# Linear-attention layer followed by a routed mixture-of-experts feed-forward with norms

A Trainium2 kernel in raw Bass, and a series of changes to it. Each change is traced through the code, then its result is given.

The kernel walks tiles of 128 tokens through three phases, `step1` for linear attention, `step2` for the shared feed-forward and the expert choice per group of four tiles, and `step3` for the expert matmuls on rows sorted by expert. Each engine has its own instruction stream in an `nc.Block()`, and buffers in SBUF and the eight PSUM banks are reused in two or four slots. Counting semaphores order the engines, for example `s_s` from the matmuls to the Vector engine and `s_chain` back. Chains of dependent Vector steps use a `Series`, whose `done` raises a semaphore by one and whose `wait` asks for everything counted so far from a base. In `slot_steps` such a series gives every token its row in `sorted_rows`, carrying `taken`, `room` and `shift` from group to group in two slots.

## The inputs

The reference program's inputs, by name, type and shape:

~~~text
L0_attn_x: float32 [16, 256, 128]
L0_attn_mask: int32 [4, 256]
L0_attn_Wq: float32 [128, 128]
L0_attn_bq: float32 [128]
L0_attn_Wk: float32 [128, 128]
L0_attn_bk: float32 [128]
L0_attn_Wv: float32 [128, 128]
L0_attn_bv: float32 [128]
L0_attn_Wo: float32 [128, 128]
L0_attn_bo: float32 [128]
L0_ffn_w_router: float32 [16, 128]
L0_ffn_gate_up_proj: float32 [16, 128, 512]
L0_ffn_down_proj: float32 [16, 256, 128]
L0_ffn_w_gate: float32 [256, 128]
L0_ffn_w_up: float32 [256, 128]
L0_ffn_w_down: float32 [128, 256]
~~~

## The kernel

This version passes the check below. Parts that the changes do not touch are left out, as marked.

~~~python
from contextlib import ExitStack
import concourse.bass as bass
from concourse import mybir
F32 = mybir.dt.float32
BF16 = mybir.dt.bfloat16
I32 = mybir.dt.int32
U32 = mybir.dt.uint32
ALU = mybir.AluOpType
ACT = mybir.ActivationFunctionType
AX = mybir.AxisListType.X
P = 128
EPS = 1e-5
EPS_DEN = 1e-6
RSQRT_MAGIC = float(0x5F3759DF)
def live(index, count):
    return not isinstance(index, int) or 0 <= index < count
def at_least(eng, sem, count):
    if not isinstance(count, int) or count > 0:
        eng.wait_ge(sem, count)
def run_steps(eng, body, first, lo, hi, last, unroll, ring):
    assert (hi - lo) % unroll == 0 and unroll % ring == 0
    for s in range(first, lo):
        body(s, s % ring)
    with eng.Fori(0, (hi - lo) // unroll) as i:
        for s in range(lo, lo + unroll):
            body(i * unroll + s, s % ring)
    for s in range(hi, last):
        body(s, s % ring)
def run_quads(eng, body, first, lo, hi, last):
    assert (hi - lo) % 2 == 0
    for q in range(first, lo):
        for k in range(4):
            body(q, k)
    with eng.Fori(0, (hi - lo) // 2) as i:
        for q in range(lo, lo + 2):
            for k in range(4):
                body(i * 2 + q, k)
    for q in range(hi, last):
        for k in range(4):
            body(q, k)
def tiles(first, count=1):
    return bass.ds(first, count) if not isinstance(first, int) else slice(first, first + count)
def flat(ap):
    return ap.rearrange("p a b -> p (a b)")
class Series:
    def __init__(self, eng, sem, base):
        self.eng, self.sem, self.count = eng, sem, base
    def done(self, ins):
        ins.then_inc(self.sem, 1)
        self.count = self.count + 1
    def wait(self):
        at_least(self.eng, self.sem, self.count)
def rstd_steps(nc, series, st, width, scratch, rs, nm):
    mean_even, sq_even, mean_odd, sq_odd = st[1], st[2], st[4], st[5]
    ve, y, t, mean2 = scratch
    tensor, scalar, fused = nc.vector.tensor_tensor, nc.vector.tensor_scalar, nc.vector.scalar_tensor_tensor
    series.wait()
    yield series.done(tensor(t, mean_even, mean_odd, ALU.subtract))
    yield series.done(tensor(ve, sq_even, sq_odd, ALU.add))
    yield series.done(tensor(mean2, mean_even, mean_odd, ALU.add))
    series.wait()
    yield series.done(scalar(ve, ve, 1.0 / width, EPS, ALU.mult, ALU.add))
    yield series.done(fused(out=t, in0=t, scalar=0.25, in1=t, op0=ALU.mult, op1=ALU.mult))
    series.wait()
    yield series.done(tensor(ve, ve, t, ALU.add))
    series.wait()
    yield series.done(scalar(t.bitcast(I32), ve.bitcast(I32), 1, None, ALU.logical_shift_right))
    series.wait()
    yield series.done(scalar(y.bitcast(I32), t.bitcast(I32), -1.0, RSQRT_MAGIC, ALU.mult, ALU.add))
    for k in range(3):
        series.wait()
        yield series.done(tensor(t, y, y, ALU.mult))
        series.wait()
        yield series.done(fused(out=t, in0=t, scalar=-0.5, in1=ve, op0=ALU.mult, op1=ALU.mult))
        series.wait()
        yield series.done(fused(out=rs if k == 2 else y, in0=t, scalar=1.5, in1=y, op0=ALU.add, op1=ALU.mult))
    series.wait()
    yield fused(out=nm, in0=mean2, scalar=-0.5, in1=rs, op0=ALU.mult, op1=ALU.mult)
RSTD_STEPS = 17
ALLOC_STEPS = 17
def finish(steps):
    for ins in steps:
        pass
    return ins
def build(nc, x, wq, wk, wv, wo, bq, bk, bv, bo, w_router_t, gate_up, down, w_gate_t, w_up_t, w_down_t, out):
    B, S, D = x.shape
    NH = 16
    HD = D // NH
    E = w_router_t.shape[1]
    F = w_gate_t.shape[1]
    FC = F // P
    NTOK = B * S
    NT = NTOK // P
    TPB = S // P
    ST = (NTOK + E * (P - 1)) // P
    GT = 4
    NG = NT // GT
    QUADS = -(-ST // 4)
    GD = GT * D
    KVW = NH * HD * HD
    CW = D + NH
    assert D == P and TPB == 2 and NT % GT == 0
    RW = 2 * D + 4
    SCALE, SHIFT, TOKEN = 2 * D, 2 * D + 1, 2 * D + 2
    x_dram = x.rearrange("b s d -> (b s) d").rearrange("(t p) d -> p t d", p=P)
    out_rows = out.rearrange("b s d -> (b s) d")
    sorted_rows = nc.dram_tensor("sorted_rows", (ST * P, RW), F32, kind="Internal").ap()
    sorted_tiles = sorted_rows.rearrange("(j p) d -> p j d", p=P)
    cleared_rows = sorted_rows.rearrange("(p j) d -> p j d", p=P)
    with ExitStack() as ctx:
        def sb(name, shape, dt=F32):
            return ctx.enter_context(nc.sbuf_tensor(name, shape, dt))
        def sem(name):
            return ctx.enter_context(nc.semaphore(name))
# ... lines 115 to 166 left out
        scratch2 = sb("scratch2", [P, 4, 2, GT])
        ya = sb("ya", [P, 2, GD])
        xm = sb("xm", [P, 2, GD])
        xmT = sb("xmT", [P, 2, GD])
        silu_g = sb("silu_g", [P, FC, GD])
        hT = sb("hT", [P, FC, GD])
        top = sb("top", [P, 2, GT])
        first_top = sb("first_top", [P, GT])
        is_top = sb("is_top", [P, GT, E])
        chosen = sb("chosen", [P, 2, GT, E], BF16)
        half_tanh = sb("half_tanh", [P, GT])
        score = sb("score", [P, 2, GT])
        taken = sb("taken", [P, 2, E])
        room = sb("room", [P, 2, E])
        shift = sb("shift", [P, 2, E])
        need = sb("need", [P, E], I32)
        given = sb("given", [P, E])
        shift_new = sb("shift_new", [P, E])
        shift_gain = sb("shift_gain", [P, E])
        room_left = sb("room_left", [P, E])
        shift_taken = sb("shift_taken", [P, E])
        moved = sb("moved", [P, E])
        in_new = sb("in_new", [P, GT, E])
        slot_of = sb("slot_of", [P, GT, E])
        slot = sb("slot", [P, GT])
        slot_i = sb("slot_i", [P, NT], I32)
        all_ends = sb("all_ends", [P, NG + 1, E])
        passed = sb("passed", [P, NG, E])
        tile_rank = sb("tile_rank", [P, 1])
        tile_expert = sb("tile_expert", [1, P], I32)
        xs = sb("xs", [P, 2, D])
        xsT = sb("xsT", [P, 2, D])
        w_now = sb("w_now", [P, 2, 2 * F])
        silu_e = sb("silu_e", [P, 2, F])
        hT_e = sb("hT_e", [P, 2, F])
        stats3 = sb("stats3", [P, 4, 6])
        scratch3 = sb("scratch3", [P, 4, 4])
        rstd3 = sb("rstd3", [P, 4])
        nmean3 = sb("nmean3", [P, 4])
        yn = sb("yn", [P, 4, D])
        token_i = sb("token_i", [P, ST], I32)
        pair = [ctx.enter_context(nc.psum_tensor(f"banks{2 * i}", [P, 1024], F32)) for i in range(4)]
        bank = [pair[i // 2][:, 512 * (i % 2):512 * (i % 2 + 1)] for i in range(8)]
        CHUNKS = [(0, 4), (4, 12), (12, NT)]
        s_x = [sem(f"x_loaded{i}") for i in range(len(CHUNKS))]
        s_w = sem("attention_weights_loaded")
        s_bias = sem("bias_loaded")
        s_w2 = sem("ffn_weights_loaded")
        s_wexp = sem("expert_weights_loaded")
        s_iota = sem("indices_written")
        s_const = sem("constants_written")
        s_zero = sem("zeros_written")
        s_cleared = sem("sorted_rows_cleared")
        s_setup = sem("setup_steps")
        s_bias_series = sem("bias_and_mask_steps")
        s_bias_rows = sem("bias_rows_written")
        s_norm1 = sem("norm1_ready")
        s_xn = sem("xn_ready")
# ... lines 225 to 279 left out
        s_de = sem("expert_down")
        s_sum = sem("ffn_summed")
        s_stats3 = sem("ffn_stats_ready")
        s_series3 = sem("norm_steps3")
        s_yn = sem("ffn_normed")
        s_fin = sem("output_ready")
        s_fin_last = sem("last_outputs_ready")
        s_out = sem("output_stored")
        CH = 7
        Z_READ, S_READ = [2, 1], [4, 3]
        SN = RSTD_STEPS + 1
        EXTRA, MAINS_FROM = 3, 11
        SQ = RSTD_STEPS + 1
        ADDED_BY_POOL = 4 * (QUADS - 2)
        ps_qkv = [bank[0], bank[1]]
        ps_s = [pair[1], pair[2]]
        ps_xT, ps_o = bank[6], bank[7]
        ps_t2, ps_r, ps_y2, ps_rank = bank[6], bank[0], bank[1], bank[7]
        ps_g, ps_u = [bank[2], bank[3]], [bank[4], bank[5]]
        ps_gue, ps_ye, ps_xs = [bank[2], bank[3]], [bank[0], bank[1]], bank[6]
        ps_turn = bank[5]
        block = ctx.enter_context(nc.Block())
        @block.sync
        def _(sp):
            for c, (t0, t1) in enumerate(CHUNKS):
                sp.dma_start(rows[:, t0:t1, 0:D], x_dram[:, t0:t1, :]).then_inc(s_x[c], 16)
                if c == 0:
                    for n, w in enumerate((wq, wk, wv)):
                        sp.dma_start(w_qkv[:, n * D:(n + 1) * D], w).then_inc(s_w, 16)
                    sp.dma_start(w_o[:], wo).then_inc(s_w, 16)
            sp.dma_start(w_r[:], w_router_t).then_inc(s_w2, 16)
# ... lines 311 to 334 left out
        def _(pool):
# ... lines 336 to 339 left out
            nc.gpsimd.iota(head_start[:, 0:D].rearrange("p (h d) -> p h d", h=NH), [[HD, NH], [0, HD]], 0, 0, **whole)
            nc.gpsimd.iota(head_start[:, D:CW], [[HD, NH]], 0, 0, **whole).then_inc(s_iota, 1)
            nc.gpsimd.iota(row_start[:], [[0, 1]], 0, P, **whole).then_inc(s_iota, 1)
            nc.gpsimd.memset(rows[:, NT:ST, :], 0.0).then_inc(s_zero, 1)
            nc.gpsimd.iota(rows[:, 0:NT, TOKEN], [[-P, NT]], NTOK, -1, **whole)
            nc.gpsimd.memset(rows[:, 0:NT, TOKEN + 1], 0.0)
            def step1(t, u):
                pool.wait_ge(s_elu, 2 * (t + 1))
                at_least(pool, s_att, t - 3)
                nc.gpsimd.tensor_tensor(qk[:, u, :], ex[:, u % 2, :], rl[:, u % 2, :], ALU.add).then_inc(s_qk, 1)
                pool.wait_ge(s_qk, t + 1)
                pool.wait_ge(s_v, t + 1)
                at_least(pool, s_s, t - 2)
                k = qk[:, u, D:2 * D].rearrange("p (h o d) -> p h o d", h=NH, o=1).to_broadcast([P, NH, HD, HD])
                v = vv[:, u % 2, 0:D].rearrange("p (h m o) -> p h m o", h=NH, o=1).to_broadcast([P, NH, HD, HD])
                nc.gpsimd.tensor_tensor(kv[:, u, :].rearrange("p (h m d) -> p h m d", h=NH, m=HD),
                                        k, v, ALU.mult).then_inc(s_kv, 1)
            run_steps(pool, step1, 0, 4, 28, NT, 8, 4)
            for g in range(NG):
# ... lines 359 to 361 left out
                nc.gpsimd.tensor_scalar(score[:, u, :], half_tanh[:], 0.5, 0.5,
                                        ALU.mult, ALU.add).then_inc(s_score, 1)
                pool.wait_ge(s_score, g + 1)
                pos = slice(GT * (g + 1), GT * (g + 2))
                nc.gpsimd.tensor_tensor(rows[:, own, SCALE], rstd2[:, 0, pos], score[:, u, :],
                                        ALU.mult).then_inc(s_scale, 1)
                nc.gpsimd.tensor_tensor(rows[:, own, SHIFT], nmean2[:, 0, pos], score[:, u, :],
                                        ALU.mult).then_inc(s_scale, 1)
                pool.wait_ge(s_scale, 2 * g + 2)
                pool.wait_ge(s_sh_out, g + 1)
# ... lines 372 to 374 left out
                for t in range(GT * g, GT * (g + 1)):
                    nc.gpsimd.indirect_dma_start(
                        out=sorted_rows, out_offset=bass.IndirectOffsetOnAxis(ap=slot_i[:, t:t + 1], axis=0),
                        in_=rows[:, t, :], in_offset=None).then_inc(s_scattered, 16)
            for j in range(ST + 1):
                if j < ADDED_BY_POOL:
# ... lines 381 to 394 left out
        def _(act):
            for n, b in enumerate((bq, bk, bv, bo)):
                act.dma_start(bias[:, n * D:(n + 1) * D],
                               b.rearrange("(o d) -> o d", o=1).to_broadcast([P, D])).then_inc(s_bias, 16)
            def step1(t, u):
                if live(t + 4, NT):
# ... lines 401 to 404 left out
                    nc.scalar.activation(xn[:, u % 2, :], flat(rows[:, tiles(at), 0:D]), ACT.Identity,
                                         bias=nm1[:, tiles(at)], scale=rs1[:, tiles(at)]).then_inc(s_xn, 1)
                if live(t + 3, NT):
                    act.wait_ge(s_xn_t, t + 4)
# ... lines 409 to 429 left out
                if live(t - 1, NT):
                    act.wait_ge(s_y, t)
                    nc.scalar.copy(flat(rows[:, tiles(t - 1), D:2 * D]), ps_o[:, D:2 * D]).then_inc(s_y_out, 1)
                if u % 2 and live(t, NT):
                    act.wait_ge(s_carried, t + 1)
# ... lines 435 to 479 left out
            def step3(q, u):
                j = 4 * q + u
                if live(j + 4, ST):
# ... lines 483 to 487 left out
                    nc.scalar.activation(xs[:, u % 2, :], flat(r[:, :, 0:D]), ACT.Identity,
                                         bias=flat(r[:, :, SHIFT:SHIFT + 1]),
                                         scale=flat(r[:, :, SCALE:SCALE + 1])).then_inc(s_xs, 1)
                if live(j + 3, ST):
                    act.wait_ge(s_xs_t, j + 4)
# ... lines 493 to 498 left out
                if live(j + 4, ST):
                    nc.scalar.copy(w_now[:, u % 2, :], flat(w_exp[:, bass.ds(e, 1), :])).then_inc(s_wn, 1)
            run_quads(act, step3, -1, 1, 9, 12)
        @block.vector
        def _(dve):
            setup = Series(dve, s_setup, 0)
            dve.wait_ge(s_iota, 2)
            nc.vector.tensor_scalar(ident[:], col_index[:], row_index[:], None, ALU.is_equal).then_inc(s_const, 1)
            def stats_of(t0, t1):
                for t in range(t0, t1):
                    yield nc.vector.bn_stats(stats[:, t, :], rows[:, t, 0:D])
            def norm_chunk(c, series):
                r = slice(*CHUNKS[c])
                return rstd_steps(nc, series, [stats[:, r, n] for n in range(6)], D,
                                  [scratch1[:, n, r] for n in range(4)], rs1[:, r], nm1[:, r])
            def bias_steps(series):
                yield series.done(nc.vector.memset(bias_rows[:], 0.0))
                dve.wait_ge(s_bias, 64)
                for n in range(3):
                    src = bias if n == 0 else bias_left
                    yield series.done(nc.vector.tensor_copy(bias_part[:, n, :], src[:]))
                    series.wait()
                    if n < 2:
                        yield series.done(nc.vector.tensor_tensor(bias_left[:], src[:], bias_part[:, n, :],
                                                                  ALU.subtract))
                    yield nc.vector.tensor_copy(bias_rows[32 * n:32 * n + 1, :],
                                                bias_part[32 * n:32 * n + 1, n, :]).then_inc(s_bias_rows, 1)
                    series.wait()
            def constant_steps(series):
                yield nc.vector.memset(ones_bf[:], 1.0).then_inc(s_const, 1)
                yield nc.vector.tensor_scalar(upto[:], col_index[:], row_index[:], None, ALU.is_ge).then_inc(s_const, 1)
                yield nc.vector.memset(vv[:, :, D:CW], 1.0).then_inc(s_const, 1)
                yield nc.vector.tensor_scalar(before_bf[:], col_index[:], row_index[:], None,
                                              ALU.is_gt).then_inc(s_const, 1)
                yield nc.vector.tensor_scalar(from_last[:], col_index[:, 0:E], -1.0, float(E),
                                              ALU.mult, ALU.add).then_inc(s_const, 1)
                yield nc.vector.memset(ones[:, 0:E], 1.0)
                dve.wait_ge(s_iota, 3)
                yield nc.vector.tensor_scalar(in_head[:], head_start[:], row_index_less[:], None, ALU.is_ge)
                yield series.done(nc.vector.tensor_scalar(head_mask[:], head_start[:], row_index[:], None, ALU.is_le))
                series.wait()
                yield series.done(nc.vector.tensor_tensor(head_mask[:], head_mask[:], in_head[:], ALU.mult))
                yield nc.vector.memset(taken[:, 1, :], 0.0)
                yield nc.vector.memset(room[:, 1, :], 0.0)
                yield nc.vector.memset(shift[:, 1, :], 0.0)
                yield nc.vector.memset(all_ends[:, 0, :], 0.0).then_inc(s_const, 1)
            dve.wait_ge(s_x[0], 16)
            setup.done(finish(stats_of(*CHUNKS[0])))
            bias_series = Series(dve, s_bias_series, 0)
            biases, constants = bias_steps(bias_series), constant_steps(bias_series)
            for n, ins in enumerate(norm_chunk(0, setup)):
                last = ins
                if n % 2:
                    next(biases)
            last.then_inc(s_norm1, 1)
            for ins in biases:
                next(constants)
            dve.wait_ge(s_x[1], 16)
            setup.done(finish(stats_of(*CHUNKS[1])))
            later = stats_of(*CHUNKS[2])
            dve.wait_ge(s_x[2], 16)
            for ins in norm_chunk(1, setup):
                last = ins
                next(constants, None), next(later)
            last.then_inc(s_norm1, 1)
            setup.done(finish(later))
            finish(norm_chunk(2, setup)).then_inc(s_norm1, 1)
            def step1(t, u, others=iter(())):
                def other(count=3):
                    for _ in range(count):
                        next(others, None)
                if live(t, NT):
                    dve.wait_ge(s_z, t + 1)
                    at_least(dve, s_chain, CH * t)
                    q = qk[:, u, 0:D]
                    nc.vector.tensor_tensor(zq[:], ps_qkv[u % 2][:, 3 * D:4 * D], q, ALU.mult).then_inc(s_chain, 1)
                    other()
                if u % 2 == 0 and live(t, NT):
                    nc.vector.tensor_tensor(carry[:], ps_qkv[0][:, 0:CW], head_mask[:], ALU.mult).then_inc(s_chain, 1)
                    other()
                if live(t, NT):
                    dve.wait_ge(s_chain, CH * t + Z_READ[u % 2])
                    nc.vector.tensor_reduce(den[:], zq[:].rearrange("p (h d) -> p h d", h=NH), AX,
                                            ALU.add).then_inc(s_chain, 1)
                    other()
                    dve.wait_ge(s_s, t + 1)
                    ins = nc.vector.tensor_tensor(
                        prod[:].rearrange("p (h m d) -> p h m d", h=NH, m=HD),
                        ps_s[u % 2][:].rearrange("p (h m d) -> p h m d", h=NH, m=HD),
                        qk[:, u, 0:D].rearrange("p (h o d) -> p h o d", h=NH, o=1).to_broadcast([P, NH, HD, HD]),
                        ALU.mult)
                    ins.then_inc(s_chain, 1)
                    other()
                    multiplied = S_READ[u % 2]
                    dve.wait_ge(s_chain, CH * t + multiplied)
                    nc.vector.tensor_reduce(num[:], prod[:].rearrange("p (n d) -> p n d", d=HD), AX,
                                            ALU.add).then_inc(s_chain, 1)
                    other()
                    if u % 2 == 0:
                        nc.vector.tensor_scalar(rden[:], den[:], EPS_DEN, None, ALU.add).then_inc(s_chain, 1)
                        other()
                    else:
                        dve.wait_ge(s_c_out, t + 1)
                        nc.vector.scalar_tensor_tensor(out=rden[:], in0=den[:], scalar=EPS_DEN, in1=carried[:, D:CW],
                                                       op0=ALU.add, op1=ALU.add).then_inc(s_chain, 1)
                        other()
# ... lines 605 to 612 left out
                    nc.vector.tensor_tensor(att[:, u % 2, :].rearrange("p (h m) -> p h m", h=NH),
                                            num[:].rearrange("p (h m) -> p h m", h=NH),
                                            rden[:].rearrange("p (h o) -> p h o", o=1).to_broadcast([P, NH, HD]),
                                            ALU.mult).then_inc(s_att, 1)
                other(99)
            def slot_steps(g, u):
# ... lines 619 to 622 left out
                def wide(ap):
                    return ap.rearrange("p (o e) -> p o e", o=1).to_broadcast([P, GT, E])
                ranks = ps_rank[:, 0:GT * E].rearrange("p (t e) -> p t e", e=E)
                totals = ps_rank[:, GT * E:(GT + 1) * E]
                yield sr.done(tensor(taken[:, now, :], taken[:, last, :], totals, ALU.add))
                yield sr.done(tensor(room_left[:], room[:, last, :], taken[:, last, :], ALU.subtract))
                yield sr.done(tensor(shift_taken[:], shift[:, last, :], taken[:, last, :], ALU.add))
                sr.wait()
                yield sr.done(fused(out=need[:], in0=taken[:, now, :], scalar=float(P - 1), in1=room[:, last, :],
                                    op0=ALU.add, op1=ALU.subtract))
                yield sr.done(tensor(in_new[:], ranks, wide(room_left[:]), ALU.is_ge))
                yield sr.done(tensor(slot_of[:], ranks, wide(shift_taken[:]), ALU.add))
                sr.wait()
                yield sr.done(scalar(need[:], need[:], 7, 7, ALU.logical_shift_right, ALU.logical_shift_left))
                sr.wait()
                yield sr.done(nc.vector.tensor_tensor_scan(given[:], ones[:, 0:E], need[:], 0.0, ALU.mult, ALU.add))
                yield sr.done(tensor(room[:, now, :], room[:, last, :], need[:], ALU.add))
                sr.wait()
                ends = flat(all_ends[:, tiles(g + 1), :])
                yield sr.done(scalar(ends, given[:], flat(all_ends[:, tiles(g), E - 1:E]), None, ALU.add))
                sr.wait()
                yield sr.done(tensor(shift_new[:], ends, room[:, now, :], ALU.subtract))
                sr.wait()
                yield sr.done(tensor(shift_gain[:], shift_new[:], shift[:, last, :], ALU.subtract))
                sr.wait()
                yield sr.done(tensor(in_new[:], in_new[:], wide(shift_gain[:]), ALU.mult))
                yield sr.done(fused(out=moved[:], in0=need[:], scalar=0.0, in1=shift_gain[:],
                                    op0=ALU.is_gt, op1=ALU.mult))
                sr.wait()
                yield sr.done(tensor(slot_of[:], slot_of[:], in_new[:], ALU.add))
                yield tensor(shift[:, now, :], shift[:, last, :], moved[:], ALU.add)
                sr.wait()
                yield sr.done(tensor(slot_of[:], slot_of[:], chosen[:, now, :, :], ALU.mult))
                sr.wait()
                yield sr.done(nc.vector.tensor_reduce(slot[:], slot_of[:], AX, ALU.add))
                sr.wait()
                yield nc.vector.tensor_copy(slot_i[:, tiles(GT * g, GT)], slot[:]).then_inc(s_slot, 1)
            def h_and_choice_steps(s, u):
                logits = ps_r[:, 0:GT * E].rearrange("p (k e) -> p k e", e=E)
                def h(f):
                    dve.wait_ge(s_silu, 2 * s + 1 + f)
                    at_least(dve, s_sh, s)
                    return nc.vector.tensor_tensor(hT[:, f, :], silu_g[:, f, :], ps_u[f][:], ALU.mult).then_inc(s_h, 1)
                final = isinstance(s, int) and s == NG - 1
                if not final:
# ... lines 668 to 677 left out
                yield nc.vector.tensor_tensor(
                    is_top[:], is_top[:], from_last[:].rearrange("p (o e) -> p o e", o=1).to_broadcast([P, GT, E]),
                    ALU.mult).then_inc(s_route, 1)
                dve.wait_ge(s_route, 3 * s + 2)
                yield nc.vector.tensor_reduce(first_top[:], is_top[:], AX, ALU.max).then_inc(s_route, 1)
# ... lines 683 to 722 left out
            def step2(s, u):
                slots = slot_steps(s - 1, 1 - u) if live(s - 1, NG) else iter(())
                mains = h_and_choice_steps(s, u) if live(s, NG) else iter(())
                for n, ins in enumerate(prepare_steps(s, u)):
                    for _ in range(EXTRA if n == GT - 1 else 1):
                        next(slots, None)
                    if n >= MAINS_FROM and (n - MAINS_FROM) % 2 == 0:
                        next(mains, None)
                for ins in slots:
                    pass
                for ins in mains:
                    pass
            run_steps(dve, step1, 0, 4, 28, 28, 8, 4)
            step1(NT - 4, 0, prepare_steps(-3, 1))
            step1(NT - 3, 1)
            step1(NT - 2, 2, prepare_steps(-2, 0))
            step1(NT - 1, 3)
            run_steps(dve, step2, -1, 1, 5, NG + 1, 2, 2)
            dve.wait_ge(s_slot, NG)
            dve.wait_ge(s_iota, 4)
            setup.done(nc.vector.tensor_scalar(flat(passed[:]), flat(all_ends[:, 1:, :]), row_start[:], None, ALU.is_le))
            setup.wait()
            nc.vector.tensor_reduce(tile_rank[:], flat(passed[:]), AX, ALU.add).then_inc(s_tile_rank, 1)
            dve.wait_ge(s_tile_row, 1)
            setup.done(nc.vector.tensor_copy(tile_expert[:], ps_turn[0:1, 0:P]))
            setup.wait()
            nc.vector.tensor_scalar(tile_expert[:], tile_expert[:], E - 1, None, ALU.bitwise_and).then_inc(s_experts, 1)
            norms3 = {}
            def step3(q, u):
                j = 4 * q + u
                def norm_step(count=1):
                    for _ in range(count):
                        next(norms3["steps"], None)
                if u == 0 and live(q - 1, QUADS):
                    n = min(4, ST - 4 * (q - 1)) if isinstance(q, int) else 4
                    norm = Series(dve, s_series3, SQ * (q - 1))
# ... lines 759 to 762 left out
                if live(j - 8, ST):
# ... lines 764 to 768 left out
                    nc.vector.tensor_scalar(yn[:, u, :], flat(rows[:, i, D:2 * D]), rstd3[:, u:u + 1],
                                            nmean3[:, u:u + 1], ALU.mult, ALU.add).then_inc(s_yn, 1)
                if u:
                    norm_step()
                at_least(dve, s_sum, min(j, ST) if isinstance(j, int) else j)
                if live(j + 2, ST):
                    dve.wait_ge(s_silue, j + 3)
                    at_least(dve, s_de, j + 1)
                    nc.vector.tensor_tensor(hT_e[:, u % 2, :], silu_e[:, u % 2, :], ps_gue[u % 2][:, F:2 * F],
                                            ALU.mult).then_inc(s_he, 1)
                if u:
                    norm_step()
                if live(j - 1, ST):
                    nc.vector.bn_stats(stats3[:, (u + 3) % 4, :],
                                       flat(rows[:, tiles(j - 1), D:2 * D])).then_inc(s_stats3, 1)
                norm_step()
                if live(j - 8, ST) and isinstance(j, int) and j - 8 >= ADDED_BY_POOL:
# ... lines 786 to 795 left out
            def norm_quad(q, n, norm):
                dve.wait_ge(s_stats3, min(4 * q, ST) if isinstance(q, int) else 4 * q)
                for ins in rstd_steps(nc, norm, [stats3[:, 0:n, k] for k in range(6)], D,
                                      [scratch3[:, k, 0:n] for k in range(4)], rstd3[:, 0:n], nmean3[:, 0:n]):
                    last = ins
                    yield ins
                norm.done(last)
                c = tiles(4 * (q - 1), n)
                yield nc.vector.tensor_scalar(token_i[:, c], rows[:, c, TOKEN], -1.0, float(NTOK),
                                              ALU.mult, ALU.add)
            run_quads(dve, step3, -1, 3, 11, QUADS + 2)
        @block.tensor
        def _(pe):
            def step1(t, u):
                odd = u % 2
                if live(t, NT):
                    pe.wait_ge(s_qk, t + 1)
                    pe.wait_ge(s_v, t + 1)
                    if isinstance(t, int) and t == 0:
                        pe.wait_ge(s_const, 4)
                    ins = nc.tensor.matmul(ps_qkv[u % 2][:, 3 * D:4 * D], upto[:], qk[:, u, D:2 * D],
                                           start=True, stop=True)
                    if not odd:
                        ins = nc.tensor.matmul(ps_qkv[0][:, 0:CW], qk[:, u, D:2 * D], vv[:, 0, :],
                                               start=True, stop=True)
                    ins.then_inc(s_z, 1)
                    pe.wait_ge(s_kv, t + 1)
                    at_least(pe, s_chain, CH * (t - 2) + S_READ[odd])
                    for half in range(2):
                        cols = slice(half * 512, (half + 1) * 512)
                        ins = nc.tensor.matmul(ps_s[u % 2][:, cols], upto[:], kv[:, u, cols], start=True, stop=True)
                    ins.then_inc(s_s, 1)
                if not odd and live(t - 1, NT):
                    pe.wait_ge(s_c_out, t)
                if live(t + 3, NT):
                    pe.wait_ge(s_xn, t + 4)
                    at_least(pe, s_xnT, t + 3)
                    nc.tensor.transpose(ps_xT[:, 0:D], xn[:, (u + 3) % 2, :], ident[:]).then_inc(s_xn_t, 1)
                if odd and live(t, NT):
                    nc.tensor.transpose(ps_xT[:, D:2 * D], qk[:, u, 0:D], ident[:]).then_inc(s_q_t, 2)
                if live(t - 1, NT):
                    pe.wait_ge(s_att, t)
                    at_least(pe, s_y_out, t - 1)
                    nc.tensor.transpose(ps_o[:, 0:D], att[:, (u + 1) % 2, :], ident[:]).then_inc(s_att_t, 1)
                if live(t + 2, NT):
                    pe.wait_ge(s_xnT, t + 3)
                    if isinstance(t, int) and t == -2:
                        pe.wait_ge(s_const, 2)
                        pe.wait_ge(s_bias_rows, 3)
                        pe.wait_ge(s_w, 64)
# ... lines 846 to 848 left out
                    nc.tensor.matmul(ps_qkv[u % 2][:, 0:3 * D], xnT[:, u % 2, :], w_qkv[:],
                                     start=False, stop=True).then_inc(s_qkv, 1)
                if live(t - 1, NT):
                    pe.wait_ge(s_attT, t)
                    nc.tensor.matmul(ps_o[:, D:2 * D], ones_bf[:], bias_rows[:, 3 * D:4 * D],
                                     start=True, stop=False)
                    nc.tensor.matmul(ps_o[:, D:2 * D], attT[:], w_o[:], start=False, stop=True).then_inc(s_y, 1)
                if odd and live(t, NT):
                    pe.wait_ge(s_qT, t + 1)
                    pe.wait_ge(s_chain, CH * (t - 1) + Z_READ[0])
                    nc.tensor.matmul(ps_xT[:, 2 * D:2 * D + CW], qT[:], carry[:], start=True, stop=True
                                     ).then_inc(s_carried, 2)
            pe.wait_ge(s_const, 1)
            run_steps(pe, step1, -3, 4, 28, NT + 1, 8, 4)
            def step2(s, u):
                def gate_up_of(f):
                    if live(s, NG):
                        at_least(pe, s_h, 2 * s - 1 + f)
                        nc.tensor.matmul(ps_g[f][:], w_g[:, f * P:(f + 1) * P], xmT[:, u % 2, :],
                                         start=True, stop=True)
                        nc.tensor.matmul(ps_u[f][:], w_u[:, f * P:(f + 1) * P], xmT[:, u % 2, :],
                                         start=True, stop=True).then_inc(s_gu, 1)
                if live(s, NG):
                    pe.wait_ge(s_xmT, s + 1)
# ... lines 873 to 887 left out
                def rank():
                    n = GT * E
                    pick = chosen[:, u, :, :].rearrange("p k e -> p (k e)")
                    pe.wait_ge(s_chosen, s + 1)
                    nc.tensor.matmul(ps_rank[:, 0:n], before_bf[:], pick, start=True, stop=False)
                    for k in range(1, GT):
                        nc.tensor.matmul(ps_rank[:, k * E:n], ones_bf[:], pick[:, 0:n - k * E],
                                         start=False, stop=k == GT - 1)
                    for k in range(GT):
                        ins = nc.tensor.matmul(ps_rank[:, n:n + E], ones_bf[:], pick[:, k * E:(k + 1) * E],
                                               start=k == 0, stop=k == GT - 1)
                    ins.then_inc(s_rank, 1)
# ... lines 900 to 911 left out
            pe.wait_ge(s_w2, 64)
            pe.wait_ge(s_const, 7)
            pe.wait_ge(s_xnT, NT)
            pe.wait_ge(s_c_out, NT)
# ... lines 916 to 919 left out
            pe.wait_ge(s_tile_rank, 1)
            nc.tensor.matmul(ps_turn[0:1, 0:P], tile_rank[:], ident[:], start=True, stop=True).then_inc(s_tile_row, 1)
            def step3(q, u):
                j = 4 * q + u
# ... lines 924 to 949 left out
_INS = ["x", "wq", "wk", "wv", "wo", "bq", "bk", "bv", "bo", "w_router_t", "gate_up", "down",
        "w_gate_t", "w_up_t", "w_down_t"]
def kernel(**inputs):
# ... lines 953 to 966 left out
    for name in _INS:
        a = np.ascontiguousarray(laid[name])
        arrays[f"in_{name}"] = a
        args.append(nc.dram_tensor(f"in_{name}", a.shape, mybir.dt.from_np(a.dtype), kind="ExternalInput").ap())
    out = nc.dram_tensor("out_0", laid["x"].shape, F32, kind="ExternalOutput").ap()
# ... lines 972 to 975 left out
~~~

## The check

Each version is built for the chip and then run in the instruction-level simulator with its race detector on. The run must end, and the outputs must be finite and agree with the reference within bounds. A version can fail by a data race (a PSUM bank conflict among them), a semaphore race, a deadlock, NaN or inf, wrong values, a read of memory that it has not written, or a refusal by the build. The simulator fills memory that was never written with NaN and refuses most reads of bytes that still belong to an earlier tile.

## Change 1, to the kernel above

~~~diff
--- before.py
+++ after.py
@@ -77,7 +77,7 @@
     series.wait()
     yield fused(out=nm, in0=mean2, scalar=-0.5, in1=rs, op0=ALU.mult, op1=ALU.mult)
 RSTD_STEPS = 17
-ALLOC_STEPS = 17
+ALLOC_STEPS = 18
 def finish(steps):
     for ins in steps:
         pass
@@ -179,7 +179,9 @@
         taken = sb("taken", [P, 2, E])
         room = sb("room", [P, 2, E])
         shift = sb("shift", [P, 2, E])
+        ends = sb("ends", [P, 2, E])
         need = sb("need", [P, E], I32)
+        grown = sb("grown", [P, E])
         given = sb("given", [P, E])
         shift_new = sb("shift_new", [P, E])
         shift_gain = sb("shift_gain", [P, E])
@@ -190,7 +192,7 @@
         slot_of = sb("slot_of", [P, GT, E])
         slot = sb("slot", [P, GT])
         slot_i = sb("slot_i", [P, NT], I32)
-        all_ends = sb("all_ends", [P, NG + 1, E])
+        all_ends = sb("all_ends", [P, NG, E])
         passed = sb("passed", [P, NG, E])
         tile_rank = sb("tile_rank", [P, 1])
         tile_expert = sb("tile_expert", [1, P], I32)
@@ -635,18 +637,20 @@
                 sr.wait()
                 yield sr.done(scalar(need[:], need[:], 7, 7, ALU.logical_shift_right, ALU.logical_shift_left))
                 sr.wait()
-                yield sr.done(nc.vector.tensor_tensor_scan(given[:], ones[:, 0:E], need[:], 0.0, ALU.mult, ALU.add))
-                yield sr.done(tensor(room[:, now, :], room[:, last, :], need[:], ALU.add))
-                sr.wait()
-                ends = flat(all_ends[:, tiles(g + 1), :])
-                yield sr.done(scalar(ends, given[:], flat(all_ends[:, tiles(g), E - 1:E]), None, ALU.add))
-                sr.wait()
-                yield sr.done(tensor(shift_new[:], ends, room[:, now, :], ALU.subtract))
+                yield sr.done(nc.vector.tensor_copy(grown[:], need[:]))
+                sr.wait()
+                yield sr.done(nc.vector.tensor_tensor_scan(given[:], ones[:, 0:E], grown[:], 0.0, ALU.mult, ALU.add))
+                yield sr.done(tensor(room[:, now, :], room[:, last, :], grown[:], ALU.add))
+                sr.wait()
+                yield sr.done(scalar(ends[:, now, :], given[:], ends[:, last, E - 1:E], None, ALU.add))
+                sr.wait()
+                yield sr.done(tensor(shift_new[:], ends[:, now, :], room[:, now, :], ALU.subtract))
+                yield nc.vector.tensor_copy(flat(all_ends[:, tiles(g), :]), ends[:, now, :])
                 sr.wait()
                 yield sr.done(tensor(shift_gain[:], shift_new[:], shift[:, last, :], ALU.subtract))
                 sr.wait()
                 yield sr.done(tensor(in_new[:], in_new[:], wide(shift_gain[:]), ALU.mult))
-                yield sr.done(fused(out=moved[:], in0=need[:], scalar=0.0, in1=shift_gain[:],
+                yield sr.done(fused(out=moved[:], in0=grown[:], scalar=0.0, in1=shift_gain[:],
                                     op0=ALU.is_gt, op1=ALU.mult))
                 sr.wait()
                 yield sr.done(tensor(slot_of[:], slot_of[:], in_new[:], ALU.add))
@@ -740,7 +744,7 @@
             run_steps(dve, step2, -1, 1, 5, NG + 1, 2, 2)
             dve.wait_ge(s_slot, NG)
             dve.wait_ge(s_iota, 4)
-            setup.done(nc.vector.tensor_scalar(flat(passed[:]), flat(all_ends[:, 1:, :]), row_start[:], None, ALU.is_le))
+            setup.done(nc.vector.tensor_scalar(flat(passed[:]), flat(all_ends[:]), row_start[:], None, ALU.is_le))
             setup.wait()
             nc.vector.tensor_reduce(tile_rank[:], flat(passed[:]), AX, ALU.add).then_inc(s_tile_rank, 1)
             dve.wait_ge(s_tile_row, 1)
~~~

The running block ends move to a two-slot `ends` buffer that is copied into a shorter `all_ends`, and `need` is copied to `grown` for later steps, with `ALLOC_STEPS` raised to 18. Two things are to be checked: whether `ALLOC_STEPS` equals the increments `slot_steps` makes per group, and whether every slot of `ends` is written before `slot_steps` reads it as `ends[:, last, E - 1:E]`.

`slot_steps` in this version calls `sr.done` eighteen times per group: three steps up to `shift_taken`, three up to `slot_of`, the shift of `need`, the copy to `grown`, the scan, `room`, `ends`, `shift_new`, `shift_gain`, `in_new`, `moved`, and three more on the way to `slot`. The copies into `all_ends` and `slot_i` and the write of `shift` are not counted. `ALLOC_STEPS = 18` equals that number, so this place holds.

The first group comes from `step2` at `s = 1`, `u = 1`, which calls `slot_steps(s - 1, 1 - u)`: group 0, with slot 0 current and slot 1 last. `constant_steps` clears slot 1 of `taken`, `room` and `shift` for that reason. `ends` is declared by this diff, and its one writer is the step with `ends[:, now, :]` as output. In group 0 that instruction writes slot 0 and takes its scalar from `ends[:, last, E - 1:E]` in slot 1, whose first write is due in group 1. The last memset still names `all_ends[:, 0, :]`, another buffer. Group 0 therefore reads bytes of `ends` that were never written.

Verdict: it reads memory that it has not written, or goes out of bounds.

Result: the version read memory that it had not written, or went out of bounds.

~~~text
RuntimeError: Attempt to read data for sbuf tensor ends (id: 73) accessed memory that's uninitialized
~~~

## Change 2, to the kernel above

~~~diff
--- before.py
+++ after.py
@@ -77,7 +77,7 @@
     series.wait()
     yield fused(out=nm, in0=mean2, scalar=-0.5, in1=rs, op0=ALU.mult, op1=ALU.mult)
 RSTD_STEPS = 17
-ALLOC_STEPS = 17
+ALLOC_STEPS = 18
 def finish(steps):
     for ins in steps:
         pass
@@ -179,7 +179,9 @@
         taken = sb("taken", [P, 2, E])
         room = sb("room", [P, 2, E])
         shift = sb("shift", [P, 2, E])
+        ends = sb("ends", [P, 2, E])
         need = sb("need", [P, E], I32)
+        grown = sb("grown", [P, E])
         given = sb("given", [P, E])
         shift_new = sb("shift_new", [P, E])
         shift_gain = sb("shift_gain", [P, E])
@@ -190,7 +192,7 @@
         slot_of = sb("slot_of", [P, GT, E])
         slot = sb("slot", [P, GT])
         slot_i = sb("slot_i", [P, NT], I32)
-        all_ends = sb("all_ends", [P, NG + 1, E])
+        all_ends = sb("all_ends", [P, NG, E])
         passed = sb("passed", [P, NG, E])
         tile_rank = sb("tile_rank", [P, 1])
         tile_expert = sb("tile_expert", [1, P], I32)
@@ -541,7 +543,7 @@
                 yield nc.vector.memset(taken[:, 1, :], 0.0)
                 yield nc.vector.memset(room[:, 1, :], 0.0)
                 yield nc.vector.memset(shift[:, 1, :], 0.0)
-                yield nc.vector.memset(all_ends[:, 0, :], 0.0).then_inc(s_const, 1)
+                yield nc.vector.memset(ends[:, 1, :], 0.0).then_inc(s_const, 1)
             dve.wait_ge(s_x[0], 16)
             setup.done(finish(stats_of(*CHUNKS[0])))
             bias_series = Series(dve, s_bias_series, 0)
@@ -635,18 +637,20 @@
                 sr.wait()
                 yield sr.done(scalar(need[:], need[:], 7, 7, ALU.logical_shift_right, ALU.logical_shift_left))
                 sr.wait()
-                yield sr.done(nc.vector.tensor_tensor_scan(given[:], ones[:, 0:E], need[:], 0.0, ALU.mult, ALU.add))
-                yield sr.done(tensor(room[:, now, :], room[:, last, :], need[:], ALU.add))
-                sr.wait()
-                ends = flat(all_ends[:, tiles(g + 1), :])
-                yield sr.done(scalar(ends, given[:], flat(all_ends[:, tiles(g), E - 1:E]), None, ALU.add))
-                sr.wait()
-                yield sr.done(tensor(shift_new[:], ends, room[:, now, :], ALU.subtract))
+                yield sr.done(nc.vector.tensor_copy(grown[:], need[:]))
+                sr.wait()
+                yield sr.done(nc.vector.tensor_tensor_scan(given[:], ones[:, 0:E], grown[:], 0.0, ALU.mult, ALU.add))
+                yield sr.done(tensor(room[:, now, :], room[:, last, :], grown[:], ALU.add))
+                sr.wait()
+                yield sr.done(scalar(ends[:, now, :], given[:], ends[:, last, E - 1:E], None, ALU.add))
+                sr.wait()
+                yield sr.done(tensor(shift_new[:], ends[:, now, :], room[:, now, :], ALU.subtract))
+                yield nc.vector.tensor_copy(flat(all_ends[:, tiles(g), :]), ends[:, now, :])
                 sr.wait()
                 yield sr.done(tensor(shift_gain[:], shift_new[:], shift[:, last, :], ALU.subtract))
                 sr.wait()
                 yield sr.done(tensor(in_new[:], in_new[:], wide(shift_gain[:]), ALU.mult))
-                yield sr.done(fused(out=moved[:], in0=need[:], scalar=0.0, in1=shift_gain[:],
+                yield sr.done(fused(out=moved[:], in0=grown[:], scalar=0.0, in1=shift_gain[:],
                                     op0=ALU.is_gt, op1=ALU.mult))
                 sr.wait()
                 yield sr.done(tensor(slot_of[:], slot_of[:], in_new[:], ALU.add))
@@ -740,7 +744,7 @@
             run_steps(dve, step2, -1, 1, 5, NG + 1, 2, 2)
             dve.wait_ge(s_slot, NG)
             dve.wait_ge(s_iota, 4)
-            setup.done(nc.vector.tensor_scalar(flat(passed[:]), flat(all_ends[:, 1:, :]), row_start[:], None, ALU.is_le))
+            setup.done(nc.vector.tensor_scalar(flat(passed[:]), flat(all_ends[:]), row_start[:], None, ALU.is_le))
             setup.wait()
             nc.vector.tensor_reduce(tile_rank[:], flat(passed[:]), AX, ALU.add).then_inc(s_tile_rank, 1)
             dve.wait_ge(s_tile_row, 1)
~~~

The running block ends move to a two-slot `ends`, cleared in its slot 1 and copied per group into a shorter `all_ends`, and `grown` takes a copy of `need`. Two things are to be checked: whether the first group's `ends[:, last, E - 1:E]` reads the cleared slot, and whether the uncounted copies into `all_ends` have landed before `passed` is computed from them.

Group 0 runs as `slot_steps(0, 0)`, called from `step2` at `s = 1`, `u = 1`, so it writes slot 0 and reads slot 1. `constant_steps` now ends with `nc.vector.memset(ends[:, 1, :], 0.0)`, beside the memsets of slot 1 of `taken`, `room` and `shift`. Its thirteen instructions issue inside the eighteen steps of `norm_chunk(1, setup)`, and `norm_chunk(2, setup)` then waits on Vector steps issued after them. Group 0 reads zeros, and each later group reads the slot that the group before it wrote.

The copy into `all_ends[:, tiles(g), :]` follows an `sr.wait()` that counts the write of `ends[:, now, :]`. Behind it come the counted steps `shift_gain` through `slot`, each awaited, then the copy to `slot_i` that raises `s_slot`. A wait on a later Vector instruction covers the earlier ones: the kernel above relies on this where `setup.done(finish(stats_of(*CHUNKS[0])))` raises its semaphore on the last of four `bn_stats` and one wait lets `norm_chunk` read all four. `dve.wait_ge(s_slot, NG)` covers the copies in the same way before `passed` starts. Indices 0 to `NG - 1` fill `all_ends`, and eighteen `sr.done` calls match `ALLOC_STEPS = 18`.

Verdict: it passes the check.

Result: the version passed the check.

## Change 3, on top of change 2

~~~diff
--- before.py
+++ after.py
@@ -650,7 +650,7 @@
                 yield sr.done(tensor(shift_gain[:], shift_new[:], shift[:, last, :], ALU.subtract))
                 sr.wait()
                 yield sr.done(tensor(in_new[:], in_new[:], wide(shift_gain[:]), ALU.mult))
-                yield sr.done(fused(out=moved[:], in0=grown[:], scalar=0.0, in1=shift_gain[:],
+                yield sr.done(fused(out=moved[:], in0=need[:], scalar=0.0, in1=shift_gain[:],
                                     op0=ALU.is_gt, op1=ALU.mult))
                 sr.wait()
                 yield sr.done(tensor(slot_of[:], slot_of[:], in_new[:], ALU.add))
~~~

The step that computes `moved` takes the integer buffer `need` as its first input in place of the copy `grown`. Two things are to be checked: whether `need` still holds the current group's rounded counts, fully written, when `moved` is computed, and whether comparing the I32 `need` with 0.0 gives the same result as comparing `grown`.

`need` is written twice in a group: by the `fused` step that adds `float(P - 1)`, and in place by the step with `ALU.logical_shift_right, ALU.logical_shift_left`. The `sr.wait()` behind the shift counts it, since `ALLOC_STEPS = 18` equals the eighteen `sr.done` calls of a group. The steps for `grown`, `given`, `ends`, `shift_new` and `shift_gain`, with their waits, then stand before `moved`. The next writer of `need` is the `fused` step of the next group, behind a wait that counts `moved`, the fifteenth step of this one. `need` holds this group's rounded counts, complete.

`grown` comes from `nc.vector.tensor_copy(grown[:], need[:])` into an F32 buffer, a conversion from integer to fp32. The Trainium skill's page "VectorE: DVE Perf Modes" says that the engine computes in FP32 and converts integer operands, exactly below 2^24. `need` is a multiple of 128 for a group of `GT * P` = 512 tokens, far under that bound. `ALU.is_gt` against 0.0 sees the same number from either buffer, and the step keeps its one `sr.done`.

Verdict: it passes the check.

Result: the version passed the check.

## Change 4, on top of change 2

~~~diff
--- before.py
+++ after.py
@@ -77,7 +77,7 @@
     series.wait()
     yield fused(out=nm, in0=mean2, scalar=-0.5, in1=rs, op0=ALU.mult, op1=ALU.mult)
 RSTD_STEPS = 17
-ALLOC_STEPS = 18
+ALLOC_STEPS = 17
 def finish(steps):
     for ins in steps:
         pass
@@ -207,8 +207,7 @@
         nmean3 = sb("nmean3", [P, 4])
         yn = sb("yn", [P, 4, D])
         token_i = sb("token_i", [P, ST], I32)
-        pair = [ctx.enter_context(nc.psum_tensor(f"banks{2 * i}", [P, 1024], F32)) for i in range(4)]
-        bank = [pair[i // 2][:, 512 * (i % 2):512 * (i % 2 + 1)] for i in range(8)]
+        bank = [ctx.enter_context(nc.psum_tensor(f"bank{i}", [P, 512], F32)) for i in range(8)]
         CHUNKS = [(0, 4), (4, 12), (12, NT)]
         s_x = [sem(f"x_loaded{i}") for i in range(len(CHUNKS))]
         s_w = sem("attention_weights_loaded")
@@ -294,7 +293,7 @@
         SQ = RSTD_STEPS + 1
         ADDED_BY_POOL = 4 * (QUADS - 2)
         ps_qkv = [bank[0], bank[1]]
-        ps_s = [pair[1], pair[2]]
+        ps_s = [(bank[2], bank[3]), (bank[4], bank[5])]
         ps_xT, ps_o = bank[6], bank[7]
         ps_t2, ps_r, ps_y2, ps_rank = bank[6], bank[0], bank[1], bank[7]
         ps_g, ps_u = [bank[2], bank[3]], [bank[4], bank[5]]
@@ -584,11 +583,13 @@
                                             ALU.add).then_inc(s_chain, 1)
                     other()
                     dve.wait_ge(s_s, t + 1)
-                    ins = nc.vector.tensor_tensor(
-                        prod[:].rearrange("p (h m d) -> p h m d", h=NH, m=HD),
-                        ps_s[u % 2][:].rearrange("p (h m d) -> p h m d", h=NH, m=HD),
-                        qk[:, u, 0:D].rearrange("p (h o d) -> p h o d", h=NH, o=1).to_broadcast([P, NH, HD, HD]),
-                        ALU.mult)
+                    for half in range(2):
+                        w = KVW // 2
+                        qb = qk[:, u, half * D // 2:(half + 1) * D // 2].rearrange(
+                            "p (h o d) -> p h o d", h=NH // 2, o=1).to_broadcast([P, NH // 2, HD, HD])
+                        ins = nc.vector.tensor_tensor(
+                            prod[:, half * w:(half + 1) * w].rearrange("p (h m d) -> p h m d", h=NH // 2, m=HD),
+                            ps_s[u % 2][half][:].rearrange("p (h m d) -> p h m d", h=NH // 2, m=HD), qb, ALU.mult)
                     ins.then_inc(s_chain, 1)
                     other()
                     multiplied = S_READ[u % 2]
@@ -826,8 +827,8 @@
                     pe.wait_ge(s_kv, t + 1)
                     at_least(pe, s_chain, CH * (t - 2) + S_READ[odd])
                     for half in range(2):
-                        cols = slice(half * 512, (half + 1) * 512)
-                        ins = nc.tensor.matmul(ps_s[u % 2][:, cols], upto[:], kv[:, u, cols], start=True, stop=True)
+                        ins = nc.tensor.matmul(ps_s[u % 2][half][:], upto[:], kv[:, u, half * 512:(half + 1) * 512],
+                                               start=True, stop=True)
                     ins.then_inc(s_s, 1)
                 if not odd and live(t - 1, NT):
                     pe.wait_ge(s_c_out, t)
~~~

PSUM is declared as eight single banks, the multiply into `prod` is split into two halves with one `s_chain` increment, and `ALLOC_STEPS` goes from 18 to 17. Two things are to be checked: whether the increment on the second half covers both halves for every waiter on `s_chain`, and whether `ALLOC_STEPS` equals the number of increments `slot_steps` makes per group.

The two halves of the multiply go down the Vector queue in order, and `ins` ends as the second, so `s_chain` still gets one increment and `CH = 7` and `S_READ` stay right. A wait on the second half covers the first, just as in the passing kernel `setup.done(finish(stats_of(*CHUNKS[0])))` raises its semaphore on the last of four `bn_stats` and one wait covers all four. The reduce into `num` and the PE's reuse of `ps_s` both wait on that increment. This place holds.

`slot_steps` calls `sr.done` eighteen times per group, `grown` included, while `ALLOC_STEPS = 17`. Group 0 counts from 0 and leaves the semaphore at 18. Group 1 counts from 17, so its first `sr.wait()`, after `taken`, `room_left` and `shift_taken`, asks for 20. The first two of these already bring 18 to 20, and the wait passes with `shift_taken` open. The step for `slot_of` then reads `wide(shift_taken[:])` with no semaphore ordering it: a data race. The steps for `need` and `in_new` stand between, and the Trainium skill's page "VectorE: DVE Perf Modes" measured one intervening op as enough on a chip, so this first read breaks the detector's rule.

Verdict: it fails with a data race.

Result: the version failed with a data race.

~~~text
RaceCondition: Single-core race (core 0)
READ(shift_taken) without proper synchronization with prior op WRITE(shift_taken) which is DVE instruction #572, but this READ is only synchronized with DVE instructions through #570.
Prior Instruction I-3530 : DVE TensorTensor out=[dt.float32@shift_taken_set:[[16, 128], [1, 16]]] in=[dt.float32@shift_set:[[32, 128], [1, 16]], dt.float32@taken_set:[[32, 128], [1, 16]]] op=AluOpType.add  update:S[allocation_steps]++1
Current Instruction I-3549 : DVE TensorTensor out=[dt.float32@slot_of_set:[[64, 128], [1, 64]]] in=[dt.float32@bank7_set:[[512, 128], [1, 64]], dt.float32@shift_taken_set:[[16, 128], [0, 4], [1, 16]]] op=AluOpType.add  update:S[allocation_steps]++1
~~~

## Change 5, on top of change 2

~~~diff
--- before.py
+++ after.py
@@ -207,8 +207,7 @@
         nmean3 = sb("nmean3", [P, 4])
         yn = sb("yn", [P, 4, D])
         token_i = sb("token_i", [P, ST], I32)
-        pair = [ctx.enter_context(nc.psum_tensor(f"banks{2 * i}", [P, 1024], F32)) for i in range(4)]
-        bank = [pair[i // 2][:, 512 * (i % 2):512 * (i % 2 + 1)] for i in range(8)]
+        bank = [ctx.enter_context(nc.psum_tensor(f"bank{i}", [P, 512], F32)) for i in range(8)]
         CHUNKS = [(0, 4), (4, 12), (12, NT)]
         s_x = [sem(f"x_loaded{i}") for i in range(len(CHUNKS))]
         s_w = sem("attention_weights_loaded")
@@ -294,7 +293,7 @@
         SQ = RSTD_STEPS + 1
         ADDED_BY_POOL = 4 * (QUADS - 2)
         ps_qkv = [bank[0], bank[1]]
-        ps_s = [pair[1], pair[2]]
+        ps_s = [(bank[2], bank[3]), (bank[4], bank[5])]
         ps_xT, ps_o = bank[6], bank[7]
         ps_t2, ps_r, ps_y2, ps_rank = bank[6], bank[0], bank[1], bank[7]
         ps_g, ps_u = [bank[2], bank[3]], [bank[4], bank[5]]
@@ -584,11 +583,13 @@
                                             ALU.add).then_inc(s_chain, 1)
                     other()
                     dve.wait_ge(s_s, t + 1)
-                    ins = nc.vector.tensor_tensor(
-                        prod[:].rearrange("p (h m d) -> p h m d", h=NH, m=HD),
-                        ps_s[u % 2][:].rearrange("p (h m d) -> p h m d", h=NH, m=HD),
-                        qk[:, u, 0:D].rearrange("p (h o d) -> p h o d", h=NH, o=1).to_broadcast([P, NH, HD, HD]),
-                        ALU.mult)
+                    for half in range(2):
+                        w = KVW // 2
+                        qb = qk[:, u, half * D // 2:(half + 1) * D // 2].rearrange(
+                            "p (h o d) -> p h o d", h=NH // 2, o=1).to_broadcast([P, NH // 2, HD, HD])
+                        ins = nc.vector.tensor_tensor(
+                            prod[:, half * w:(half + 1) * w].rearrange("p (h m d) -> p h m d", h=NH // 2, m=HD),
+                            ps_s[u % 2][half][:].rearrange("p (h m d) -> p h m d", h=NH // 2, m=HD), qb, ALU.mult)
                     ins.then_inc(s_chain, 1)
                     other()
                     multiplied = S_READ[u % 2]
@@ -826,8 +827,8 @@
                     pe.wait_ge(s_kv, t + 1)
                     at_least(pe, s_chain, CH * (t - 2) + S_READ[odd])
                     for half in range(2):
-                        cols = slice(half * 512, (half + 1) * 512)
-                        ins = nc.tensor.matmul(ps_s[u % 2][:, cols], upto[:], kv[:, u, cols], start=True, stop=True)
+                        ins = nc.tensor.matmul(ps_s[u % 2][half][:], upto[:], kv[:, u, half * 512:(half + 1) * 512],
+                                               start=True, stop=True)
                     ins.then_inc(s_s, 1)
                 if not odd and live(t - 1, NT):
                     pe.wait_ge(s_c_out, t)
~~~

PSUM is declared as eight single banks instead of four pairs, and the multiply of `ps_s` into `prod` becomes two half-width instructions. Two things are to be checked: whether the one `s_chain` increment, on the second half, covers both halves for every waiter, and whether each half pairs the same heads of `qk`, `prod` and the bank that the matmul from `kv` filled.

The half loop leaves `ins` as the second multiply, so a tile still adds one to `s_chain` here, the fourth step for even `u` and the third for odd, as `S_READ = [4, 3]` says. Among the waiters that use it are the reduce into `num`, at `CH * t + multiplied`, and the PE, at `CH * (t - 2) + S_READ[odd]`, before it refills `ps_s[u % 2]`. The Vector queue is strict FIFO, and the passing kernel already relies on one increment covering the ops before it: `setup.done(finish(stats_of(*CHUNKS[0])))` counts the last of four `bn_stats`, and one wait lets `norm_chunk` read all four. The increment on the second half covers the first half's read of its bank and its write of `prod` in the same way. In the other direction `s_s` rises on the second matmul, and matmuls complete in program order.

With `D` = 128 and `NH = 16`, `HD` is 8 and a head takes 64 columns of `kv`. Half 0 uses `qk` columns 0 to 63, heads 0 to 7, and `prod` columns 0 to 511; half 1 takes the other eight heads. The matmul fills `ps_s[u % 2][half]` from `kv` columns `half * 512` onward, the same eight heads. Eight tiles of 512 F32 fill the eight 2 KiB banks exactly.

Verdict: it passes the check.

Result: the version passed the check.

## Change 6, on top of change 2

~~~diff
--- before.py
+++ after.py
@@ -77,7 +77,7 @@
     series.wait()
     yield fused(out=nm, in0=mean2, scalar=-0.5, in1=rs, op0=ALU.mult, op1=ALU.mult)
 RSTD_STEPS = 17
-ALLOC_STEPS = 18
+ALLOC_STEPS = 17
 def finish(steps):
     for ins in steps:
         pass
~~~

The constant `ALLOC_STEPS` goes from 18 to 17, and nothing else is edited. Two things are to be checked: whether `ALLOC_STEPS` equals the number of increments that `sr.done` makes in `slot_steps` for one group, and whether each `sr.wait()` in groups after the first requires every step issued before it, such as the write of `slot` that the copy to `slot_i` reads.

`slot_steps` in the version it starts from calls `sr.done` eighteen times per group, from the sum into `taken` to the reduce into `slot`, with the copy to `grown` among them. `ALLOC_STEPS` is now 17, one short. Group 0 counts from 0, so its own waits are exact, and it leaves the semaphore at 18.

Group 1 counts from 17. After `taken`, `room_left` and `shift_taken` its first `sr.wait()` asks for 17 + 3 = 20, and 18 plus the first two steps is already 20. The wait passes with `shift_taken` unfinished. `need` and `in_new` read results of the first two steps, but the sum into `slot_of` reads `wide(shift_taken[:])`, and no semaphore orders that read behind its write. This is the first race met.

The group's last wait asks for 35, which 18 plus seventeen steps reaches, so the reduce into `slot` is not covered when the copy to `slot_i` reads it. The Trainium skill's page "VectorE: DVE Perf Modes" says that the engine's pipeline flush does not make a read after a write safe. Each later group lags by one more.

Verdict: it fails with a data race.

Result: the version failed with a data race.

~~~text
RaceCondition: Single-core race (core 0)
READ(shift_taken) without proper synchronization with prior op WRITE(shift_taken) which is DVE instruction #540, but this READ is only synchronized with DVE instructions through #538.
Prior Instruction I-3514 : DVE TensorTensor out=[dt.float32@shift_taken_set:[[16, 128], [1, 16]]] in=[dt.float32@shift_set:[[32, 128], [1, 16]], dt.float32@taken_set:[[32, 128], [1, 16]]] op=AluOpType.add  update:S[allocation_steps]++1
Current Instruction I-3533 : DVE TensorTensor out=[dt.float32@slot_of_set:[[64, 128], [1, 64]]] in=[dt.float32@banks6_set+512:[[1024, 128], [1, 64]], dt.float32@shift_taken_set:[[16, 128], [0, 4], [1, 16]]] op=AluOpType.add  update:S[allocation_steps]++1
~~~
